# A change to a kernel

A Trainium2 kernel in raw Bass. Each change is traced through the code before it is run; then its result is given, and at the end why.

## The inputs

From the reference program:

~~~python
kernel_name = 'mk_conv_seq_d4_conv_nhwc512_r4_6b8c22'
~~~

The reference program's inputs, by name, type and shape:

~~~text
x: float32 [8, 16, 16, 128]
L0_conv_gn_gamma: float32 [128]
L0_conv_gn_beta: float32 [128]
L0_conv_wq: float32 [128, 128]
L0_conv_bq: float32 [128]
L0_conv_wk: float32 [128, 128]
L0_conv_bk: float32 [128]
L0_conv_wv: float32 [128, 128]
L0_conv_bv: float32 [128]
L1_conv_Wq: float32 [128, 16]
L1_conv_bq: float32 [16]
L1_conv_Wk: float32 [128, 16]
L1_conv_bk: float32 [16]
L1_conv_Wv: float32 [128, 128]
L1_conv_bv: float32 [128]
L1_conv_gamma: float32 [1]
L2_conv_Wb: float32 [128, 16]
L2_conv_Wc: float32 [128, 16]
L2_conv_Wd: float32 [128, 128]
L2_conv_gamma: float32 [1]
L3_conv_w_q: float32 [128, 128]
L3_conv_b_q: float32 [128]
L3_conv_w_k: float32 [128, 128]
L3_conv_b_k: float32 [128]
L3_conv_w_v: float32 [128, 128]
L3_conv_b_v: float32 [128]
L3_conv_w_o: float32 [128, 128]
L3_conv_b_o: float32 [128]
~~~

## The kernel

This version passes the check below. Parts that the changes do not touch are left out, as marked.

~~~python
import numpy as np
import concourse.bass as bass
from concourse import mybir
from contextlib import ExitStack
IMAGES, SIDE, C = 8, 16, 128
TOK = SIDE * SIDE
TILES = TOK // 128
GROUPS = 16
GN_EPS = 1e-3
DQK = C // 8
HEADS, DH = 8, 16
PSIDE = SIDE // 2
PTOK = PSIDE * PSIDE
HKEY = PTOK // HEADS
KEYS = HKEY * HEADS
STRIPS, STRIP = 4, 32
HALVES = HEADS // STRIPS
HTOK = TOK // HEADS
PAIRS = HEADS // 2
BANKS = 8
MASK_ROWS = STRIP // SIDE + 1
# ... lines 22 to 27 stand in the diff
    f = {"ident": np.eye(128), "group_avg": np.kron(np.eye(GROUPS), np.full((C // GROUPS,) * 2, 0.5 * GROUPS / C)),
         "inv_count": np.broadcast_to((1.0 / np.outer(n, n)).reshape(1, PTOK), (128, PTOK))}
    left, right = np.zeros((128, 128)), np.zeros((128, TILES * STRIP))
    rows = np.kron(np.eye(STRIP // SIDE), np.ones((1, SIDE)))
    for s in range(0, 128, STRIP):
        one = s + MASK_ROWS - 1
        left[s:one], left[one] = np.tile(rows, STRIPS), 1.0
        right[s:one], right[one] = np.tile(rows, TILES) * BIG, -BIG
    b = {"mask_left": left, "mask_right": right}
    return {k: v.astype(np.float32) for k, v in f.items()}, {k: v.astype(np.float32) for k, v in b.items()}
def arrange(i):
    def column(v):
        out = np.zeros((128, 1), np.float32)
        out[:v.shape[0], 0] = v
        return out
    def everywhere(v):
# ... lines 44 to 54 stand in the diff
    def in_strips(v):
        return np.tile(np.concatenate([v, np.zeros(STRIP - v.shape[0], np.float32)]), STRIPS).reshape(128, 1)
# ... lines 57 to 63 stand in the diff
         "bq0": column(i["L0_conv_bq"]), "bk0": column(i["L0_conv_bk"]), "bv0": column(i["L0_conv_bv"]),
         "bq1": in_strips(i["L1_conv_bq"]), "bk1": in_strips(i["L1_conv_bk"]), "bv1": column(i["L1_conv_bv"]),
# ... lines 66 to 73 stand in the diff
    ALU, ACT, AX = mybir.AluOpType, mybir.ActivationFunctionType, mybir.AxisListType
    x_v = x.rearrange("b (t a) w c -> (a w) b t c", t=TILES)
    out_v = out.rearrange("b (t a) w c -> b (a w) t c", t=TILES)
    ctx = ExitStack()
    with ctx:
        def sb(name, shape, dt=f32):
            return ctx.enter_context(nc.sbuf_tensor(name, shape, dt))
        def sem(name):
            return ctx.enter_context(nc.semaphore(name))
        CONST_F, CONST_B, W0, W12, W3 = range(5)
        packed = [sb(f"packed{n}", [128, ap.shape[1]], bf16 if n == CONST_B else f32) for n, (ap, _) in enumerate(packs)]
        part = {name: packed[n][:, a:b] for n, (_, where) in enumerate(packs) for name, (a, b) in where.items()}
        ident, group_avg, inv_count = part["ident"], part["group_avg"], part["inv_count"]
        mask_l, mask_r = ([part[m][STRIP * i:STRIP * i + MASK_ROWS, :] for i in range(QUAD)] for m in ("mask_left", "mask_right"))
        x_all = sb("x_all", [128, IMAGES, TILES, C])
        x_in = [x_all[:, g] for g in range(IMAGES)]
        xT = [sb(f"xT{g}", [128, TOK]) for g in range(IMAGES)]
        qT = [sb(f"qT{g}", [128, 2, TOK]) for g in range(IMAGES)]
        qk4 = [[sb(f"qk4_{layer}_{g}", [128, 2, TOK]) for g in range(0, IMAGES, QUAD)] for layer in (1, 2)]
        v = [sb(f"v{g}", [128, TILES, C]) for g in range(IMAGES)]
        prob = [sb(f"prob{g}", [128, TILES, 512]) for g in range(IMAGES)]
        probT = [sb(f"probT{g}", [128, TILES, 512]) for g in range(IMAGES)]
        negmax = [sb(f"negmax{g}", [128, TILES, HEADS]) for g in range(IMAGES)]
        total = [sb(f"total{g}", [128, TILES]) for g in range(IMAGES)]
        inv = [sb(f"inv{g}", [128, TILES, HEADS]) for g in range(IMAGES)]
        stats = sb("stats", [128, IMAGES, 2, 3])
        means = sb("means", [128, IMAGES])
        spread = sb("spread", [128, IMAGES, 2])
        scale_gn, shift_gn = sb("scale_gn", [128, IMAGES]), sb("shift_gn", [128, IMAGES])
        var_gn, neg_half = sb("var_gn", [128, IMAGES]), sb("neg_half", [128, HALF])
        warm, warm_up = sb("warm", [128, 1]), sb("warm_up", [128, TOK], bf16)
        poolT = [sb(f"poolT{i}", [128, 2, PSIDE, PSIDE]) for i in range(IMAGES // 2)]
        kv = [sb(f"kv{i}", [128, 2 * HEADS * KEYS]) for i in range(IMAGES // 2)]
# ... lines 107 to 114 stand in the diff
        steps += [("qk4", 1, 1), ("v", 1, 1), ("scores", 1, 3), ("turn", 1, 2), ("o", 1, 2)]
        steps += [("qk4", 2, 1), ("v", 2, 1), ("pair", 2, 3), ("scores", 2, 2), ("scale", 2, 2), ("probT", 2, 2), ("o", 2, 2)]
        steps += [("pool", 3, 1)]
        due, start = [], 0
        for n, (kind, layer, distance) in enumerate(steps):
            start += distance
            for g in range(IMAGES):
                if kind == "qk4":
                    if g % QUAD == QUAD - 1:
                        due.append((start + g, -n, kind, layer, g - QUAD + 1))
                elif kind != "pair":
# ... lines 126 to 134 stand in the diff
        sequence = [task[2:] for task in sorted(due)]
        sequence.insert(sequence.index(("qk4", 1, 0)), ("setup", 1, 0))
        sequence.insert(sequence.index(("qk", 0, 1)), ("group var", 0, HALF))
# ... lines 138 to 151 stand in the diff
        filled = [sem(f"filled{b}") for b in range(BANKS)]
        drained = [sem(f"drained{b}") for b in range(BANKS)]
        def psum(kind, layer, g=0):
            return bank[place[kind, layer, g] % BANKS]
        def filled_by(kind, layer, g=0):
            return filled[place[kind, layer, g] % BANKS], 1
        def drained_by(kind, layer, g=0):
            return drained[place[kind, layer, g] % BANKS], 1
        def count(kind, layer, g=0):
            return place[kind, layer, g] // BANKS + 1
        def wait_filled(eng, kind, layer, g=0):
            eng.wait_ge(filled[place[kind, layer, g] % BANKS], count(kind, layer, g))
        def wait_drained(eng, kind, layer, g=0):
            eng.wait_ge(drained[place[kind, layer, g] % BANKS], count(kind, layer, g))
        def view(ap, n):
            return ap.rearrange("p (n f) -> p n f", n=n)
        s_packed = [sem(f"packed_loaded{n}") for n in range(len(packs))]
        s_x = [sem(f"x_loaded{g}") for g in range(IMAGES)]
        s_y = sem("y_stored")
        s_warm, s_half, s_zero = sem("warm_up_set"), sem("half_set"), sem("zeros_set")
        s_gated, s_bias = sem("gates_applied"), sem("biases_scaled")
        s_norm, s_moments, s_rstd, s_factors, s_normed = (sem(n) for n in (
# ... lines 174 to 188 stand in the diff
        def _(sp):
# ... lines 190 to 199 stand in the diff
            nc.gpsimd.memset(neg_half[:, :], -0.5).then_inc(s_half, 1)
            for g in range(IMAGES):
                nc.gpsimd.memset(windows[g], 0.0).then_inc(s_windows, 1)
            for i in range(IMAGES // 2):
                nc.gpsimd.memset(vdiag[i][:, :, :, :], 0.0).then_inc(s_zero, 1)
            pool.wait_ge(s_half, 1)
            for n in range(2):
                wait_drained(pool, "group var", 0, n * HALF)
                at = slice(n * HALF, (n + 1) * HALF)
                nc.gpsimd.tensor_tensor(var_gn[:, at], var_gn[:, at], neg_half[:, :], ALU.pow).then_inc(s_rstd, 1)
            pool.wait_ge(s_packed[W12], 16)
            pool.wait_ge(s_packed[W0], 16)
# ... lines 212 to 223 stand in the diff
                    w, p = poolW[g], poolT[g // 2][:, g % 2, :, :]
                    first = g * POOL_STEPS
                    nc.gpsimd.tensor_tensor(w[:, :, :], xi[:, :, 0::2], xi[:, :, 1::2], ALU.add).then_inc(s_pool, 1)
                    pool.wait_ge(s_pool, first + 1)
                    nc.gpsimd.tensor_tensor(w[:, :, 0:PSIDE - 1], w[:, :, 0:PSIDE - 1], xi[:, :, 2::2], ALU.add)\
                        .then_inc(s_pool, 1)
                    pool.wait_ge(s_pool, first + 2)
                    nc.gpsimd.tensor_tensor(p, w[:, 0::2, :], w[:, 1::2, :], ALU.add).then_inc(s_pool, 1)
                    pool.wait_ge(s_pool, first + 3)
# ... lines 233 to 238 stand in the diff
            for g in range(2, IMAGES, 4):
                act.dma_start(x_all[:, g:g + 2], x_v[:, g:g + 2]).then_inc(s_x[g], 16)
            act.dma_start(packed[W12][:, :], packs[W12][0]).then_inc(s_packed[W12], 16)
            act.dma_start(packed[CONST_B][:, :], packs[CONST_B][0]).then_inc(s_packed[CONST_B], 16)
            act.dma_start(packed[W3][:, :], packs[W3][0]).then_inc(s_packed[W3], 16)
            def normalise(g):
                act.wait_ge(s_factors, 2 * (g // HALF + 1))
                raw = view(psum("xT", 0, g - g % 2)[:, :], 2)[:, g % 2, :] if g < HALF else xT[g][:, :]
                nc.scalar.activation(xT[g][:, :], raw, ACT.Identity, bias=shift_gn[:, g:g + 1], scale=scale_gn[:, g:g + 1])\
                    .then_inc(*(drained_by("xT", 0, g - 1) if g < HALF and g % 2 else (s_normed, 1)))
            def values(layer, g):
                wait_filled(act, "v", layer, g)
                nc.scalar.activation(v[g][:, :, :], view(psum("v", layer, g)[:, 0:TOK], TILES), ACT.Copy)\
                    .then_inc(*drained_by("v", layer, g))
            def queries_keys(layer, g):
                for n, kind in enumerate(("q4", "k4")):
                    wait_filled(act, kind, layer, g)
                    to, ps = qk4[layer - 1][g // QUAD][:, n, :], psum(kind, layer, g)[:, 0:TOK]
                    if layer == 1:
                        done = nc.scalar.activation(to, ps, ACT.Relu, bias=part[("bq1", "bk1")[n]])
                    else:
                        done = nc.scalar.activation(to, ps, ACT.Copy)
                    done.then_inc(*drained_by(kind, layer, g))
            def exponentials(layer, g):
                keys = keys_of(layer)
                act.wait_ge(s_max, nth("scores", layer, g))
                for t in range(TILES):
                    last = nc.scalar.activation(prob[g][:, t, 0:keys], psum("scores", layer, g)[:, keys * t:keys * t + keys],
                                                ACT.Exp, bias=negmax[g][:, t, 0:1], accum_out=total[g][:, t:t + 1])
                last.then_inc(*drained_by("scores", layer, g))
# ... lines 269 to 285 stand in the diff
            for g in range(HALF, IMAGES, 2):
                wait_filled(act, "xT", 0, g)
                for n in range(2):
                    last = nc.scalar.activation(xT[g + n][:, :], view(psum("xT", 0, g)[:, :], 2)[:, n, :], ACT.Copy)
                last.then_inc(*drained_by("xT", 0, g))
            for step, layer, g in sequence:
                if step == "norm":
                    normalise(g)
                if step == "qk4":
# ... lines 295 to 299 left out
                if step == "probT":
                    wait_filled(act, "probT", layer, g)
                    keys = TILES * keys_of(layer)
                    nc.scalar.activation(probT[g][:, 0, 0:keys], psum("probT", layer, g)[:, 0:keys], ACT.Copy)\
                        .then_inc(*drained_by("probT", layer, g))
                if step == "q":
                    if g == 0:
                        act.wait_ge(s_bias, 2)
                    queries3(g)
                if step == "vd":
# ... lines 310 to 330 stand in the diff
            def link(ins):
                ins.then_inc(s_norm, 1)
                steps[0] += 1
                dve.wait_ge(s_norm, steps[0])
            def moments(g):
                (wait_filled if g < HALF else wait_drained)(dve, "xT", 0, g - g % 2)
                raw = view(psum("xT", 0, g - g % 2)[:, :], 2)[:, g % 2, :] if g < HALF else xT[g][:, :]
                nc.vector.bn_stats(stats[:, g, :, :], raw).then_inc(s_moments, 1)
            def deviations(g):
                at = slice(g, g + HALF)
# ... lines 341 to 348 left out
                nc.vector.tensor_tensor(spread[:, at, :], spread[:, at, :], stats[:, at, :, 2], ALU.add)\
                    .then_inc(*drained_by("group mean", 0, g))
            def variances(g):
                at = slice(g, g + HALF)
                wait_filled(dve, "group var", 0, g)
                nc.vector.tensor_reduce(out=var_gn[:, at], in_=psum("group var", 0, g)[:, 0:2 * HALF].rearrange("p (g h) -> p g h", h=2),
                                        op=ALU.add, axis=AX.X).then_inc(*drained_by("group var", 0, g))
                dve.wait_ge(s_packed[W0], 16)
                link(nc.vector.tensor_scalar(means[:, at], means[:, at], -1.0, part["gn_gamma"], ALU.mult, ALU.mult))
            def factors(g):
                at = slice(g, g + HALF)
                dve.wait_ge(s_rstd, g // HALF + 1)
                nc.vector.tensor_scalar(scale_gn[:, at], var_gn[:, at], part["gn_gamma"], None, ALU.mult).then_inc(s_factors, 1)
                link(nc.vector.tensor_tensor(shift_gn[:, at], means[:, at], var_gn[:, at], ALU.mult))
                nc.vector.tensor_scalar(shift_gn[:, at], shift_gn[:, at], part["gn_beta"], None, ALU.add).then_inc(s_factors, 1)
            def prepare():
                nc.vector.tensor_scalar(part["bv1"], part["bv1"], part["gamma1"], None, ALU.mult).then_inc(s_bias, 1)
                nc.vector.tensor_scalar(part["bq3"], part["bq3"], float(DH) ** -0.5, None, ALU.mult).then_inc(s_bias, 1)
                dve.wait_ge(s_bias, 2)
            def queries_keys0(g):
# ... lines 369 to 371 left out
                nc.vector.tensor_scalar(qT[g][:, 1, :], ps[:, TOK:], part["bk0"], None, ALU.add).then_inc(*drained_by("qk", 0, g))
            def maxima(layer, g):
                wait_filled(dve, "scores", layer, g)
                nc.vector.tensor_reduce(out=negmax[g][:, :, 0], in_=view(psum("scores", layer, g)[:, 0:TILES * keys_of(layer)], TILES),
                                        op=ALU.max, axis=AX.X, negate=True).then_inc(s_max, 1)
            def scale_prob(layer, g):
                wait_drained(dve, "scores", layer, g)
                nc.vector.reciprocal(inv[g][:, :, 0], total[g][:, :]).then_inc(s_inv, 1)
                dve.wait_ge(s_inv, nth("scale", layer, g))
                p = prob[g][:, :, 0:TOK]
                nc.vector.tensor_tensor(p, p, inv[g][:, :, 0:1].broadcast_to([128, TILES, TOK]), ALU.mult).then_inc(s_scaled, 1)
            def turn_windows(g):
                wait_drained(dve, "scores", 1, g)
                nc.vector.reciprocal(inv[g][:, :, 0], total[g][:, :]).then_inc(s_turn, 1)
                dve.wait_ge(s_turn, TURN_STEPS * g + 1)
                p = prob[g][:, :, 0:STRIP]
                nc.vector.tensor_tensor(p, p, inv[g][:, :, 0:1].broadcast_to([128, TILES, STRIP]), ALU.mult).then_inc(s_turn, 1)
                dve.wait_ge(s_turn, TURN_STEPS * g + 2)
                dve.wait_ge(s_windows, g + 1)
                for s in range(STRIPS):
                    at = slice(STRIP * s, STRIP * s + STRIP)
                    last = nc.vector.transpose(windows[g][at, :, at], p[at])
                last.then_inc(s_turn, 1)
            def update(layer, g):
                wait_filled(dve, "o", layer, g)
                ps = psum("o", layer, g)[:, 0:TOK]
                if layer < 2:
                    last = nc.vector.scalar_tensor_tensor(out=xT[g][:, :], in0=ps, scalar=part[("bv0", "bv1")[layer]],
                                                          in1=xT[g][:, :], op0=ALU.add, op1=ALU.add)
# ... lines 401 to 422 stand in the diff
            moments(HALF)
            variances(0)
            moments(HALF + 1)
            moments(HALF + 2)
            factors(0)
            moments(HALF + 3)
            deviations(HALF)
            variances(HALF)
            factors(HALF)
            for step, layer, g in sequence:
# ... lines 433 to 444 left out
                if step == "kv":
                    if g == 0:
                        dve.wait_ge(s_packed[W3], 16)
                    half = HEADS // 2
                    for k in range(2):
                        wait_filled(dve, f"kv{k}", 3, g)
                        bias = part["bkv3"][:, half * k:half * k + half].unsqueeze(2).broadcast_to([128, half, 2 * PTOK])
                        to = kv[g // 2][:, :].rearrange("p (j c m) -> p c j m", c=HEADS, m=HKEY)[:, half * k:half * k + half, :, :]
# ... lines 453 to 471 stand in the diff
            def begin(kind, layer, g=0):
                b, n = place[kind, layer, g] % BANKS, count(kind, layer, g)
                if n > 1:
                    pe.wait_ge(drained[b], n - 1)
                return bank[b]
            def averages(kind, g, of):
                mm(begin(kind, 0, g)[:, 0:2 * HALF], group_avg, of, start=True, stop=True).then_inc(*filled_by(kind, 0, g))
            def image_ready(layer, g):
                if layer == 0 and g < HALF and g % 2:
                    wait_drained(pe, "xT", 0, g - 1)
# ... lines 482 to 485 left out
            def project(layer, g):
# ... lines 487 to 490 left out
                last.then_inc(*filled_by("qk", layer, g))
            def project4(layer, g):
                for i in range(QUAD):
                    image_ready(layer, g + i)
                for kind in ("q4", "k4"):
# ... lines 496 to 499 left out
                    last.then_inc(*filled_by(kind, layer, g))
            def values(layer, g):
# ... lines 502 to 505 left out
                last.then_inc(*filled_by("v", layer, g))
            def score0(g):
# ... lines 508 to 512 left out
                last.then_inc(*filled_by("scores", 0, g))
            def strip_of(layer, g):
                wait_drained(pe, "q4", layer, g - g % QUAD)
                wait_drained(pe, "k4", layer, g - g % QUAD)
                at = STRIP * (g % QUAD)
                return [qk4[layer - 1][g // QUAD][at:at + DQK, n, :] for n in range(2)]
            def score1(g):
# ... lines 520 to 527 left out
                last.then_inc(*filled_by("scores", 1, g))
            def score2(g):
                parts = [(*strip_of(2, g + i), begin("scores", 2, g + i)) for i in range(2)]
                for t in range(TILES):
                    for i, (q, k, ps) in enumerate(parts):
                        last = mm(ps[:, TOK * t:TOK * t + TOK], q[:, 128 * t:128 * t + 128], k, start=True, stop=True)
                        if t == TILES - 1:
                            last.then_inc(*filled_by("scores", 2, g + i))
            def turn_prob(layer, g):
                ps = begin("probT", layer, g)
                pe.wait_ge(s_scaled, nth("scale", layer, g))
# ... lines 539 to 541 left out
                last.then_inc(*filled_by("probT", layer, g))
            def apply(layer, g):
# ... lines 544 to 546 left out
                else:
                    wait_drained(pe, "probT", layer, g)
# ... lines 549 to 556 left out
                last.then_inc(*filled_by("o", layer, g))
            def keys_values3(g):
                pe.wait_ge(s_pool, (g + 2) * POOL_STEPS)
                half = HEADS // 2
                for k in range(2):
                    ps = begin(f"kv{k}", 3, g)
                    for c in range(half * k, half * k + half):
                        at = 128 * (c % half)
                        last = mm(ps[:, at:at + 2 * PTOK], part["w3kv"][:, 128 * c:128 * c + 128],
                                  poolT[g // 2][:, :, :, :].rearrange("p i h w -> p (i h w)"), start=True, stop=True)
                    last.then_inc(*filled_by(f"kv{k}", 3, g))
            def queries3(g):
                ps = begin("q", 3, g)
                for a in range(HALVES):
                    last = mm(ps[:, TOK * a:TOK * a + TOK], part["w3q"][:, 128 * a:128 * a + 128], xT[g][:, :], start=True, stop=True)
                last.then_inc(*filled_by("q", 3, g))
            def turn_values3(g):
                wait_drained(pe, "kv1", 3, g)
# ... lines 575 to 582 stand in the diff
                wait_drained(pe, "q", 3, g + 1)
                wait_drained(pe, "kv0", 3, g)
                wait_drained(pe, "kv1", 3, g)
                banks = [begin(f"scores{r}", 3, g) for r in range(STRIPS)]
                half = HEADS // TILES
                for i in range(2):
                    for jj in range(half):
                        for t in range(TILES):
                            j = half * t + jj
                            for r in range(STRIPS):
# ... lines 593 to 633 stand in the diff
                    for a in range(HALVES):
                        for t in range(TILES):
                            at = slice(KEYS * t, KEYS * t + KEYS)
                            last = mm(banks[t][:, C * i:C * i + C], o[at, a, :], part["w3o"][at, C * a:C * a + C],
                                      start=False, stop=a == HALVES - 1, skip_group_check=True)
                            if i == 1 and a == HALVES - 1:
                                last.then_inc(*filled_by(f"y{t}", 3, g))
            def turn_images(g):
                pe.wait_ge(s_x[g], 16)
                ps = begin("xT", 0, g)
                for n in range(2 * TILES):
                    last = transpose(ps[:, 128 * n:128 * n + 128], x_in[g + n // TILES][:, n % TILES, :], ident)
                last.then_inc(*filled_by("xT", 0, g))
# ... lines 647 to 659 left out
            pe.wait_ge(s_packed[CONST_F], 16)
# ... lines 661 to 672 left out
            pe.wait_ge(s_packed[W0], 16)
            for step, layer, g in sequence:
# ... lines 675 to 680 left out
                if step == "v":
                    if layer == 1 and g == 0:
                        pe.wait_ge(s_packed[W12], 16)
# ... lines 684 to 687 left out
                if step == "scores" and layer == 1:
                    if g == 0:
                        pe.wait_ge(s_packed[CONST_B], 16)
# ... lines 691 to 695 left out
                if step == "o":
                    apply(layer, g)
                if step in ("q", "kv") and g == 0:
                    pe.wait_ge(s_packed[W3], 16)
                if step == "kv":
                    keys_values3(g)
                if step == "q":
                    queries3(g)
                if step == "vd":
# ... lines 705 to 713 stand in the diff
                    out3(g)
def kernel(**inputs):
    import numpy as _np
    import ml_dtypes as _mld
    import concourse.bacc as _bacc
    from concourse import mybir as _mybir
    from concourse.bass_utils import run_bass_kernel_spmd as _run
    nc = _bacc.Bacc("TRN2", target_bir_lowering=False, num_devices=1)
    inputs = {k: _np.asarray(v) for k, v in inputs.items()}
# ... lines 723 to 725 left out
    for n, group in enumerate(groups):
        where, at = {}, 0
# ... lines 728 to 734 left out
        packs.append((nc.dram_tensor(f"in_pack{n}_dram", a.shape, _mybir.dt.from_np(a.dtype), kind="ExternalInput").ap(), where))
# ... lines 736 to 740 left out
~~~

## The check

Each version is built for the chip and then run in the instruction-level simulator with its race detector on. The run must end, and the outputs must be finite and agree with the reference within bounds. A version can fail by a data race, a semaphore race, a deadlock, NaN or inf, wrong values, a read of memory that it has not written, or a refusal by the build. The simulator fills memory that was never written with NaN and refuses most reads of bytes that still belong to an earlier tile. The race detector takes semaphore waits and drains, with what follows from them, as order. Queue order serves between TensorE's matmuls and transposes, except in the row-tile case below; on another engine it does not order a compute instruction's write after an earlier compute instruction's read, whatever the distance. It also counts as data races, when nothing orders them, two engines on one PSUM bank and 32-partition quadrant, reads included; two matmuls from different row tiles of one tiling mode into one bank and quadrant; and two Pool instructions in which different Q7 cores both read or both write the same 16 partitions, the cores being counted from each operand's start partition. A wait on an engine's compute instruction covers its earlier compute instructions. Most reads of SBUF or PSUM bytes last written under another tensor's name are refused, padding included.

## Change 1, to the kernel above

~~~diff
--- before.py
+++ after.py
@@ -22,6 +22,7 @@
 HALF = IMAGES // 2
 QUAD = STRIPS
 BIG = float(2 ** 100)
+VROW = 1 + DH
 def constants():
     n = np.full(PSIDE, 3.0)
     n[-1] = 2.0
@@ -44,11 +45,14 @@
         return np.broadcast_to(v.reshape(1, -1), (128, v.size))
     def strips(w):
         out = np.zeros((w.shape[0], HEADS, STRIP), np.float32)
-        out[:, :, 0:DH] = w.reshape(-1, HEADS, DH)
+        out[:, :, 1:1 + DH] = w.reshape(-1, HEADS, DH)
         return out.reshape(w.shape[0], HALVES * 128)
-    def pair(k, v):
-        both = np.stack([k.reshape(-1, HEADS, DH), v.reshape(-1, HEADS, DH)], axis=2)
-        return np.repeat(both[:, :, None], STRIPS, axis=2)
+    def pair(k, v, one):
+        out = np.zeros((k.reshape(-1, C).shape[0], HEADS, STRIPS, STRIP), np.float32)
+        out[..., 0] = one
+        out[..., 1:1 + DH] = k.reshape(-1, HEADS, 1, DH)
+        out[:, :, 0:2, VROW:VROW + DH // 2] = v.reshape(-1, HEADS, 2, DH // 2)
+        return out
     def halves(w):
         both = w.reshape(HALVES, 128 // HALVES, C).transpose(1, 0, 2).reshape(128 // HALVES, HALVES * C)
         return np.concatenate([both, both], axis=0)
@@ -57,7 +61,7 @@
     def strip(w):
         return np.concatenate([w, np.zeros((w.shape[0], STRIP - w.shape[1]), np.float32)], axis=1)
     bq3 = strips(i["L3_conv_b_q"].reshape(1, C)).reshape(HALVES, 128)
-    bkv3 = pair(i["L3_conv_b_k"], i["L3_conv_b_v"]).reshape(HEADS, 128).T
+    bkv3 = pair(i["L3_conv_b_k"], i["L3_conv_b_v"], 1.0).reshape(HEADS, 128).T
     return [
         {"w0q": i["L0_conv_wq"], "w0k": i["L0_conv_wk"], "w0v": i["L0_conv_wv"],
          "gn_gamma": column(i["L0_conv_gn_gamma"]), "gn_beta": column(i["L0_conv_gn_beta"]),
@@ -66,8 +70,8 @@
          "gamma1": everywhere(i["L1_conv_gamma"]), "gamma2": everywhere(i["L2_conv_gamma"]), "bq3": bq3.T},
         {"w1q": strip(i["L1_conv_Wq"]), "w1k": strip(i["L1_conv_Wk"]), "w1v": i["L1_conv_Wv"],
          "w2q": strip(i["L2_conv_Wb"]), "w2k": strip(i["L2_conv_Wc"]), "w2v": i["L2_conv_Wd"]},
-        {"w3q": strips(i["L3_conv_w_q"]), "w3o": halves(i["L3_conv_w_o"]), "bo3": everywhere(i["L3_conv_b_o"]), "bkv3": bkv3,
-         "w3kv": pair(i["L3_conv_w_k"], i["L3_conv_w_v"]).reshape(128, HEADS * 128)},
+        {"w3q": strips(i["L3_conv_w_q"]), "w3o": halves(i["L3_conv_w_o"]), "bo3": column(i["L3_conv_b_o"]), "bkv3": bkv3,
+         "w3kv": pair(i["L3_conv_w_k"], i["L3_conv_w_v"], 0.0).reshape(128, HEADS * 128)},
     ]
 def build(nc, x, packs, out):
     f32, bf16 = mybir.dt.float32, mybir.dt.bfloat16
@@ -107,8 +111,12 @@
         vdiag = [sb(f"vdiag{i}", [128, 2 * HEADS, 2, DH]) for i in range(IMAGES // 2)]
         windows = [probT[g][:, 1, 0:TOK].rearrange("p (t q) -> p t q", t=TILES) for g in range(IMAGES)]
         poolW = [prob[g][:, 0, 0:SIDE * PSIDE].rearrange("p (h w) -> p h w", w=PSIDE) for g in range(IMAGES)]
-        q3 = [qT[g][:, :, :].rearrange("p a n -> p (a n)").rearrange("p (j a n) -> p j a n", j=HEADS, a=HALVES) for g in range(IMAGES)]
-        prob3 = [prob[g][:, :, :].rearrange("p a n -> p (a n)").rearrange("p (i r m) -> p i r m", i=HEADS, r=TILES) for g in range(IMAGES)]
+        q3 = [sb(f"q3_{i}", [128, 2, HEADS // TILES, TILES, HALVES, HTOK]) for i in range(IMAGES // 2)]
+        max3 = [sb(f"max3_{i}", [128, STRIPS, HEADS]) for i in range(IMAGES // 2)]
+        max3T = [sb(f"max3T{i}", [STRIPS * HEADS, 128]) for i in range(IMAGES // 2)]
+        ones3 = sb("ones3", [128, TILES, DH])
+        inv3 = [sb(f"inv3_{i}", [128, HEADS, HALVES, HTOK]) for i in range(IMAGES // 2)]
+        xb = [sb(f"xb{g}", [128, TOK]) for g in range(IMAGES)]
         oT, y = [sb(f"oT{i}", [128, HALVES, HEADS, HTOK]) for i in range(IMAGES // 2)], x_in
         bank = [ctx.enter_context(nc.psum_tensor(f"bank{b}", [128, 512], f32)) for b in range(BANKS)]
         steps = [("norm", 0, 0), ("qk", 0, 4), ("v", 0, 3), ("scores", 0, 3), ("scale", 0, 2), ("probT", 0, 3), ("o", 0, 6)]
@@ -126,9 +134,8 @@
                     due.append((start + g, -n, kind, layer, g))
                 elif g % 2:
                     due.append((start + g, -n, kind, layer, g - 1))
-        even = [("pv", 7, 0), ("scores3", 3, 0), ("soft3", 3, 0), ("soft3", 3, 1), ("turn3", 5, 0), ("exp3", 3, 0), ("kv", 1, 0),
-                ("q", 1, 0), ("exp3", 3, 1)]
-        odd = [("y", 8, 0), ("share3", 4, 0), ("turn3", 6, 1), ("share3", 4, 1), ("vd", 2, 0), ("q", 2, 1)]
+        even = [("scores3", 5, 0), ("max3", 5, 0), ("exp3", 7, 0), ("q", 3, 0), ("pv", 7, 0), ("share3", 7, 0), ("q", 3, 1), ("neg", 5, 0)]
+        odd = [("kv", 4, 0), ("share3", 8, 1), ("y", 10, 0), ("vd", 4, 0), ("turn3", 6, 0)]
         for n, (kind, distance, i) in enumerate(even + odd):
             for g in range(0, IMAGES, 2):
                 due.append((start + g + 1 + distance, n - len(even + odd) - len(steps), kind, 3, g + i))
@@ -138,14 +145,13 @@
         order = [("xT", 0, 0), ("xT", 0, 2)]
         order += [("xT", 0, 4), ("group mean", 0, 0), ("xT", 0, 6), ("group var", 0, 0)]
         order += [("group mean", 0, HALF)]
-        parts_of = {"qk4": ("q4", "k4"), "kv": ("kv0", "kv1"), "scores3": tuple(f"scores{r}" for r in range(STRIPS)), "y": ("y0", "y1")}
-        for kind in ("norm", "pair", "scale", "turn", "pool", "setup", "soft3", "exp3", "share3"):
+        parts_of = {"qk4": ("q4", "k4"), "kv": ("kv0", "kv1"), "scores3": tuple(f"scores{r}" for r in range(STRIPS)),
+                    "turn3": tuple(f"probT{n}" for n in range(2 * TILES)), "pv": ("pv", "sum"), "y": ("y0", "y1")}
+        for kind in ("norm", "pair", "scale", "turn", "pool", "setup", "max3", "exp3", "share3"):
             parts_of[kind] = ()
         for step, layer, g in sequence:
             if step == "pair":
                 order += [("scores", layer, g), ("scores", layer, g + 1)]
-            elif step == "turn3":
-                order += [(f"probT{g % 2}", layer, g - g % 2 + i) for i in range(2)]
             elif (step, layer) != ("scores", 2):
                 order += [(kind, layer, g) for kind in parts_of.get(step, (step,))]
         place = {tile: n for n, tile in enumerate(order)}
@@ -174,15 +180,13 @@
             "norm_step", "channel_moments", "inverse_deviations", "norm_factors", "x_normed"))
         s_windows, s_turn = sem("windows_cleared"), sem("window_step")
         s_max, s_inv, s_scaled = (sem(n) for n in ("max_ready", "inv_ready", "prob_scaled"))
-        s_pool = sem("pool_step")
-        s_max3, s_exp3, s_inv3, s_share3 = (sem(n) for n in (
-            "max3_ready", "exp3_ready", "inv3_step", "prob3_scaled"))
+        s_ones = sem("ones_set")
+        s_pool, s_xb = sem("pool_step"), sem("output_bias_added")
+        s_row3, s_inv3, s_oT = (sem(n) for n in ("max3_rows_loaded", "inv3_step", "outputs3_scaled"))
         def nth(step, layer, g):
             return [(s, l, n) for s, l, n in sequence if s == step].index((step, layer, g)) + 1
         def keys_of(layer):
             return STRIP if layer == 1 else TOK
-        def strip_bank(g, r):
-            return f"scores{r}", 3, g - g % 2
         POOL_STEPS, TURN_STEPS = 5, 3
         block = ctx.enter_context(nc.Block())
         @block.sync
@@ -190,10 +194,17 @@
             for g in range(0, IMAGES, 4):
                 sp.dma_start(x_all[:, g:g + 2], x_v[:, g:g + 2]).then_inc(s_x[g], 16)
             sp.dma_start(packed[W0][:, :], packs[W0][0]).then_inc(s_packed[W0], 16)
-            for g in range(IMAGES):
-                for t in range(TILES):
-                    wait_drained(sp, f"y{t}", 3, g - g % 2)
-                sp.dma_start(out_v[g], y[g][:, :, :]).then_inc(s_y, 16)
+            for step, layer, g in sequence:
+                if step == "neg":
+                    wait_drained(sp, "neg", 3, g)
+                    for r in range(STRIPS):
+                        to = q3[g // 2][STRIP * r:STRIP * r + 1, :, :, :, :, :].rearrange("p i j t a n -> p (i j t a n)")
+                        sp.dma_start(to, max3T[g // 2][HEADS * r:HEADS * r + HEADS, :]).then_inc(s_row3, 16)
+                if step == "y":
+                    for t in range(TILES):
+                        wait_drained(sp, f"y{t}", 3, g)
+                    for i in range(2):
+                        sp.dma_start(out_v[g + i], y[g + i][:, :, :]).then_inc(s_y, 16)
             sp.wait_ge(s_y, 16 * IMAGES)
         @block.gpsimd
         def _(pool):
@@ -212,12 +223,6 @@
             for w, gate in (("w1v", "gamma1"), ("w2v", "gamma2")):
                 nc.gpsimd.tensor_scalar(part[w], part[w], part[gate], None, ALU.mult).then_inc(s_gated, 1)
             for step, layer, g in sequence:
-                if step == "share3":
-                    pool.wait_ge(s_inv3, 2 * (g + 1))
-                    for t in range(TILES):
-                        p = view(prob[g][:, t, :], HEADS)
-                        nc.gpsimd.tensor_tensor(p, p, inv[g][:, t, :].unsqueeze(2).broadcast_to([128, HEADS, KEYS]), ALU.mult)\
-                            .then_inc(s_share3, 1)
                 if step == "pool":
                     wait_drained(pool, "o", 2, g)
                     xi = xT[g][:, :].rearrange("p (h w) -> p h w", w=SIDE)
@@ -233,6 +238,9 @@
                     nc.gpsimd.tensor_tensor(p[:, 0:PSIDE - 1, :], p[:, 0:PSIDE - 1, :], w[:, 2::2, :], ALU.add).then_inc(s_pool, 1)
                     pool.wait_ge(s_pool, first + 4)
                     nc.gpsimd.tensor_tensor(p, p, view(inv_count, PSIDE), ALU.mult).then_inc(s_pool, 1)
+                    if g == 0:
+                        pool.wait_ge(s_packed[W3], 16)
+                    nc.gpsimd.tensor_scalar(xb[g][:, :], xT[g][:, :], part["bo3"], 1.0, ALU.add, ALU.mult).then_inc(s_xb, 1)
         @block.scalar
         def _(act):
             act.dma_start(packed[CONST_F][:, :], packs[CONST_F][0]).then_inc(s_packed[CONST_F], 16)
@@ -269,17 +277,18 @@
             def queries3(g):
                 wait_filled(act, "q", 3, g)
                 for a in range(HALVES):
-                    last = nc.scalar.activation(q3[g][:, :, a, :], view(psum("q", 3, g)[:, TOK * a:TOK * a + TOK], HEADS), ACT.Identity,
+                    ps = psum("q", 3, g)[:, TOK * a:TOK * a + TOK].rearrange("p (t j n) -> p t j n", t=TILES, n=HTOK)
+                    last = nc.scalar.activation(q3[g // 2][:, g % 2, :, :, a, :].rearrange("p j t n -> p t j n"), ps, ACT.Identity,
                                                 bias=part["bq3"][:, a:a + 1], scale=float(DH) ** -0.5)
                 last.then_inc(*drained_by("q", 3, g))
             def values3(g):
                 wait_filled(act, "vd", 3, g)
-                ps = psum("vd", 3, g)[:, 0:2 * PAIRS * STRIP].rearrange("p (i e) -> p i e", e=STRIP)
-                vd = vdiag[g // 2][:, :, :, :].rearrange("p (i two) c e -> p i two c e", two=2)
+                ps = psum("vd", 3, g)[:, :].rearrange("p (i s e) -> p i s e", s=2, e=STRIP)
+                vd = vdiag[g // 2][:, :, :, :].rearrange("p (i two) c (s e) -> p i two c s e", two=2, s=2)
                 for c2 in range(2):
                     for odd in range(2):
-                        last = nc.scalar.activation(vd[KEYS * c2:KEYS * c2 + KEYS, :, odd, c2, :],
-                                                    ps[KEYS * odd:KEYS * odd + KEYS, :, DH:], ACT.Copy)
+                        last = nc.scalar.activation(vd[KEYS * c2:KEYS * c2 + KEYS, :, odd, c2, :, :],
+                                                    ps[KEYS * odd:KEYS * odd + KEYS, :, :, VROW:VROW + DH // 2], ACT.Copy)
                 last.then_inc(*drained_by("vd", 3, g))
             act.wait_ge(s_packed[CONST_F], 16)
             nc.scalar.activation(warm[:, :], ident[:, 0:1], ACT.Exp)
@@ -310,21 +319,20 @@
                     if g == 0:
                         act.wait_ge(s_zero, IMAGES // 2)
                     values3(g)
+                if step == "neg":
+                    wait_filled(act, "neg", 3, g)
+                    nc.scalar.activation(max3T[g // 2][:, :], psum("neg", 3, g)[0:STRIPS * HEADS, 0:128], ACT.Copy)\
+                        .then_inc(*drained_by("neg", 3, g))
                 if step == "exp3":
-                    for r2 in range(TILES):
-                        wait_drained(act, *strip_bank(g, TILES * (g % 2) + r2))
-                    nc.scalar.activation(prob[g][:, :, :], prob[g][:, :, :], ACT.Exp).then_inc(s_exp3, 1)
-                if step == "turn3":
-                    rp = g % 2
-                    for i in (g - rp, g - rp + 1):
-                        wait_filled(act, f"probT{rp}", 3, i)
-                        nc.scalar.activation(probT[i][:, rp, :], psum(f"probT{rp}", 3, i)[:, :], ACT.Copy)\
-                            .then_inc(*drained_by(f"probT{rp}", 3, i))
-                if step == "pv":
-                    wait_filled(act, "pv", 3, g)
-                    nc.scalar.activation(oT[g // 2][:, :, :, :].rearrange("p a j n -> p j a n"),
-                                         psum("pv", 3, g)[:, :].rearrange("p (j a n) -> p j a n", a=HALVES, n=HTOK), ACT.Copy)\
-                        .then_inc(*drained_by("pv", 3, g))
+                    for n in range(2 * TILES):
+                        wait_filled(act, f"probT{n}", 3, g)
+                        nc.scalar.activation(probT[g + n // TILES][:, n % TILES, :], psum(f"probT{n}", 3, g)[:, :], ACT.Exp)\
+                            .then_inc(*drained_by(f"probT{n}", 3, g))
+                if step == "y":
+                    for t in range(TILES):
+                        wait_filled(act, f"y{t}", 3, g)
+                        nc.scalar.activation(x_all[:, g:g + 2, t, :], view(psum(f"y{t}", 3, g)[:, 0:2 * C], 2), ACT.Copy)\
+                            .then_inc(*drained_by(f"y{t}", 3, g))
         @block.vector
         def _(dve):
             steps = [0]
@@ -401,22 +409,37 @@
                 else:
                     last = nc.vector.tensor_tensor(xT[g][:, :], ps, xT[g][:, :], ALU.add)
                 last.then_inc(*drained_by("o", layer, g))
-            def soft3(g, r2):
-                tile = strip_bank(g, TILES * (g % 2) + r2)
-                wait_filled(dve, *tile)
-                s3 = view(psum(*tile)[:, :], HEADS)
-                nc.vector.tensor_reduce(out=negmax[g][:, r2, :], in_=s3, op=ALU.max, axis=AX.X, negate=True).then_inc(s_max3, 1)
-                dve.wait_ge(s_max3, TILES * g + r2 + 1)
-                nc.vector.tensor_tensor(prob3[g][:, :, r2, :], s3,
-                                        negmax[g][:, r2, :].unsqueeze(2).broadcast_to([128, HEADS, KEYS]), ALU.add)\
-                    .then_inc(*drained_by(*tile))
-            def sums3(g):
-                dve.wait_ge(s_exp3, g + 1)
-                nc.vector.tensor_reduce(out=inv[g][:, :, :], in_=prob[g][:, :, :].rearrange("p t (c m) -> p t c m", c=HEADS),
-                                        op=ALU.add, axis=AX.X).then_inc(s_inv3, 1)
-                dve.wait_ge(s_inv3, 2 * g + 1)
-                nc.vector.reciprocal(inv[g][:, :, :], inv[g][:, :, :]).then_inc(s_inv3, 1)
+            def maxima3(g):
+                for r in range(STRIPS):
+                    wait_filled(dve, f"scores{r}", 3, g)
+                    nc.vector.tensor_reduce(out=max3[g // 2][:, r, :], in_=view(psum(f"scores{r}", 3, g)[:, :], HEADS), op=ALU.max,
+                                            axis=AX.X, negate=True).then_inc(*drained_by(f"scores{r}", 3, g))
+            def share3(g, i):
+                half = HEADS // TILES
+                at = slice(TOK * i, TOK * i + TOK)
+                if i == 0:
+                    wait_filled(dve, "sum", 3, g)
+                    wait_filled(dve, "pv", 3, g)
+                to = inv3[g // 2][:, half * i:half * i + half, :, :]
+                done = nc.vector.reciprocal(to.rearrange("p j a n -> p (j a n)"), psum("sum", 3, g)[:, at])
+                if i == 0:
+                    done.then_inc(s_inv3, 1)
+                else:
+                    done.then_inc(*drained_by("sum", 3, g))
+                dve.wait_ge(s_inv3, g // 2 + 1)
+                if i == 1:
+                    wait_drained(dve, "sum", 3, g)
+                last = nc.vector.tensor_tensor(oT[g // 2][:, :, half * i:half * i + half, :].rearrange("p a j n -> p j a n"),
+                                               psum("pv", 3, g)[:, at].rearrange("p (j a n) -> p j a n", a=HALVES, n=HTOK), to, ALU.mult)
+                if i == 0:
+                    last.then_inc(s_oT, 1)
+                else:
+                    last.then_inc(*drained_by("pv", 3, g))
             nc.vector.memset(warm_up[:, :], 0.0).then_inc(s_warm, 1)
+            nc.vector.memset(ones3[:, :, :], 0.0).then_inc(s_ones, 1)
+            dve.wait_ge(s_ones, 1)
+            for c in range(TILES):
+                nc.vector.memset(ones3[KEYS * c:KEYS * c + KEYS, c, :], 1.0).then_inc(s_ones, 1)
             for g in range(HALF):
                 moments(g)
             deviations(0)
@@ -453,19 +476,10 @@
                         nc.vector.tensor_tensor(to, psum(f"kv{k}", 3, g)[:, :].rearrange("p (c j m) -> p c j m", c=half, m=HKEY),
                                                 bias.rearrange("p c (j m) -> p c j m", m=HKEY), ALU.add)\
                             .then_inc(*drained_by(f"kv{k}", 3, g))
-                if step == "soft3":
-                    for r2 in range(TILES):
-                        soft3(g, r2)
+                if step == "max3":
+                    maxima3(g)
                 if step == "share3":
-                    sums3(g)
-                if step == "y":
-                    if g == 0:
-                        dve.wait_ge(s_packed[W3], 16)
-                    for t in range(TILES):
-                        wait_filled(dve, f"y{t}", 3, g)
-                        nc.vector.tensor_tensor(x_all[:, g:g + 2, t, :], view(psum(f"y{t}", 3, g)[:, 0:2 * C], 2),
-                                                part["bo3"].unsqueeze(1).broadcast_to([128, 2, C]), ALU.add)\
-                            .then_inc(*drained_by(f"y{t}", 3, g))
+                    share3(g - g % 2, g % 2)
         @block.tensor
         def _(pe):
             mm, transpose = nc.tensor.matmul, nc.tensor.transpose
@@ -575,8 +589,8 @@
                 wait_drained(pe, "kv0", 3, g)
                 ps = begin("vd", 3, g)
                 for i in range(2 * PAIRS):
-                    last = transpose(ps[:, STRIP * i:STRIP * i + STRIP], kv[g // 2][0:STRIP, 128 * i:128 * i + 128],
-                                     ident[0:STRIP, 0:STRIP])
+                    last = transpose(ps[:, 2 * STRIP * i:2 * STRIP * i + 2 * STRIP], kv[g // 2][0:2 * STRIP, 128 * i:128 * i + 128],
+                                     ident[0:2 * STRIP, 0:2 * STRIP])
                 last.then_inc(*filled_by("vd", 3, g))
             def scores3(g):
                 wait_drained(pe, "q", 3, g)
@@ -593,41 +607,62 @@
                                 at = slice(STRIP * r, STRIP * r + STRIP)
                                 to = banks[r][KEYS * t:KEYS * t + KEYS, KEYS * (half * i + jj):KEYS * (half * i + jj) + KEYS]
                                 key = KEYS * (HEADS * i + j)
-                                last = mm(to, q3[g + i][at, j, :, :].rearrange("p a n -> p (a n)"), kv[g // 2][at, key:key + KEYS],
+                                last = mm(to, q3[g // 2][at, i, jj, t, :, :].rearrange("p a n -> p (a n)"), kv[g // 2][at, key:key + KEYS],
                                           start=True, stop=True)
                                 if i == 1 and jj == half - 1 and t == TILES - 1:
                                     last.then_inc(*filled_by(f"scores{r}", 3, g))
-            def turn_prob3(g, rp):
-                pair = g - g % 2
-                pe.wait_ge(s_share3, TILES * (pair + rp) + g % 2 + 1)
-                ps = begin(f"probT{rp}", 3, g)
+            def turn_max3(g):
+                for r in range(STRIPS):
+                    wait_drained(pe, f"scores{r}", 3, g)
+                transpose(begin("neg", 3, g)[0:STRIPS * HEADS, 0:128], max3[g // 2][:, :, :].rearrange("p r j -> p (r j)"), ident)\
+                    .then_inc(*filled_by("neg", 3, g))
+            def shifted3(g):
+                pe.wait_ge(s_row3, 16 * STRIPS * (g // 2 + 1))
+                banks = [begin(f"probT{n}", 3, g) for n in range(2 * TILES)]
                 half = HEADS // TILES
-                for jj in range(half):
-                    last = transpose(ps[:, 128 * jj:128 * jj + 128],
-                                     prob3[pair + rp][:, half * (g % 2) + jj, :, :].rearrange("p r m -> p (r m)"), ident)
-                last.then_inc(*filled_by(f"probT{rp}", 3, g))
+                for second in range(2):
+                    for j in range(HEADS):
+                        for r in ((0, 1, 2, 3) if second else (1, 0, 3, 2)):
+                            i, rp, r2 = (r + second) % 2, r // 2, r % 2
+                            at = slice(STRIP * r, STRIP * r + STRIP)
+                            key = KEYS * (HEADS * i + j)
+                            last = mm(banks[TILES * i + rp][KEYS * r2:KEYS * r2 + KEYS, KEYS * j:KEYS * j + KEYS],
+                                      kv[g // 2][at, key:key + KEYS], q3[g // 2][at, i, j % half, j // half, :, :].rearrange("p a n -> p (a n)"),
+                                      start=True, stop=True)
+                            if second and j == HEADS - 1:
+                                last.then_inc(*filled_by(f"probT{TILES * i + rp}", 3, g))
             def apply3(g):
                 wait_drained(pe, "vd", 3, g)
-                for rp in range(TILES):
-                    for i in range(2):
-                        wait_drained(pe, f"probT{rp}", 3, g + i)
+                pe.wait_ge(s_ones, 1 + TILES)
+                for n in range(2 * TILES):
+                    wait_drained(pe, f"probT{n}", 3, g)
                 ps = begin("pv", 3, g)
                 half = HEADS // TILES
                 for i in range(2):
                     for jj in range(half):
                         for t in range(TILES):
                             for rp in range(TILES):
-                                strip, at, to = KEYS * t + STRIP * rp, 128 * jj + KEYS * t, KEYS * (half * i + jj)
+                                strip, at, to = KEYS * t + STRIP * rp, KEYS * (half * t + jj), KEYS * (half * i + jj)
                                 last = mm(ps[strip:strip + STRIP, to:to + KEYS],
                                           vdiag[g // 2][:, HEADS * i + half * t + jj, :, :].rearrange("p c e -> p (c e)"),
                                           probT[g + i][:, rp, at:at + KEYS], start=True, stop=True)
                 last.then_inc(*filled_by("pv", 3, g))
+                ps = begin("sum", 3, g)
+                for i in range(2):
+                    for t in range(TILES):
+                        for rp in range(TILES):
+                            strip = KEYS * t + STRIP * rp
+                            last = mm(ps[strip:strip + STRIP, TOK * i:TOK * i + TOK], ones3[:, :, :].rearrange("p c e -> p (c e)"),
+                                      probT[g + i][:, rp, TOK * t:TOK * t + TOK], start=True, stop=True)
+                last.then_inc(*filled_by("sum", 3, g))
             def out3(g):
                 wait_drained(pe, "pv", 3, g)
+                pe.wait_ge(s_oT, g // 2 + 1)
+                pe.wait_ge(s_xb, g + 2)
                 banks = [begin(f"y{t}", 3, g) for t in range(TILES)]
                 for i in range(2):
                     for t in range(TILES):
-                        mm(banks[t][:, C * i:C * i + C], xT[g + i][:, 128 * t:128 * t + 128], ident, start=True, stop=False,
+                        mm(banks[t][:, C * i:C * i + C], xb[g + i][:, 128 * t:128 * t + 128], ident, start=True, stop=False,
                            skip_group_check=True)
                     half = HEADS // TILES
                     o = oT[g // 2][:, :, half * i:half * i + half, :].rearrange("p a j n -> p a (j n)")
@@ -705,9 +740,10 @@
                     turn_values3(g)
                 if step == "scores3":
                     scores3(g)
+                if step == "neg":
+                    turn_max3(g)
                 if step == "turn3":
-                    for i in range(2):
-                        turn_prob3(g - g % 2 + i, g % 2)
+                    shifted3(g)
                 if step == "pv":
                     apply3(g)
                 if step == "y":
~~~

### Trace

1. Hunks in order.
- `VROW` = 17.
- `strips` puts q in strip rows 1..16. `pair` puts `one` in row 0, k in rows 1..16, and v halves in rows 17..24 of strips 0 and 1.
- `bkv3` and `w3kv` follow `pair`; `bo3` becomes a column.
- New SBUF: `q3`, `max3`, `max3T`, `ones3`, `inv3`, `xb`.
- New layer-3 schedule and PSUM tiles `neg`, `probT0..3`, `sum`.
- New semaphores `s_ones`, `s_xb`, `s_row3`, `s_oT`.
- SP: four DMAs `max3T` to `q3` per pair; stores per pair.
- Pool: `share3` removed, `xb` added.
- ACT: new q and vd views, `neg` copy, Exp from PSUM, `y` copy.
- DVE: `maxima3`, `share3`, `ones3` memsets.
- PE: 64-row transposes, `turn_max3`, `shifted3`, sum matmuls, `out3` reads `xb`.

2. Space per partition. KEYS=64, HTOK=32, HALVES=2. New: `q3` 16 KiB, `inv3` 8, `xb` 8, `max3T` 2, the rest under 1: about 35 KiB. Old: `x_all`, `xT`, `qk4`, `v`, `vdiag`, `oT` 8 each, `qT` and `kv` 16 each, `prob` and `probT` 32 each, `poolT` 2, packs and small tensors about 13: about 159. The total of about 194 KiB lies under the roughly 208 usable KiB in the Trainium skill, "SBUF — State Buffer".

3. Schedule, with T counted from `start`. Pair g: q(g), q(g+1) at g+4; kv, vd at g+5; scores3, max3, neg at g+6; turn3 at g+7; exp3, pv, share3(0) at g+8; share3(1) at g+9; y at g+11. Layer 2: o at g−1, probT at g−3, scale at g−5.

4. `q` now precedes `kv`, whose `s_pool` wait used to cover `xT`, and PE `queries3` shows no wait on `o`. Is `xT[g]` read before `update(2,g)`?
- q0, q1 at T4: probT(2,6) at T3 runs `pe.wait_ge(s_scaled, nth("scale", layer, g))` for scale(2,6), a DVE step at T1, after update(2,1) at T0.
- q2, q3 at T6: vd(0) at T5 runs `wait_drained(pe, "kv1", 3, g)`, a DVE increment at T5, after update(2,3) at T2.
- q4..q7 at T8 and T10: vd(2) at T7 waits on DVE after update(2,7) at T6.
A wait on a compute instruction covers the engine's earlier compute instructions, so all eight reads are ordered.

5. Can `begin` wait on a drain that comes later? Tile n reuses the bank of tile n−8. Number probT(0) as 0..3.
- Before that, scores(0) reuse q0, q1, o(2,5), probT(2,7); probT(0) reuse scores3, q2, q3, neg0. All are drained at earlier steps.
- scores(2) are 4..7; q4=8 needs exp3(0), sorted ahead of q (n=2 against 3). pv0=9, sum0=10, q5=11, neg2=12, kv 13 and 14, vd 15.
- probT(2)=16..19 needs pv0 and sum0, drained by share3(1) at T9, sorted ahead of turn3.
- T11: kv 29 and 30, y(0) 31 and 32, vd6=33 needs pv2=25, drained by share3(1) earlier in T11.
- Last: probT(6)=47..50 needs pv4=42, drained earlier in T13; pv6=51, sum6=52, y(4), y(6) reuse finished tiles.
SP order is neg0, neg2, neg4, y0, neg6, y2, y4, y6, the same as on ACT. No cycle forms.

6. The DMA into `q3`. The scores bank r has partitions (t a n) and column groups (i jj), so `max3T` row 8r+(i jj) holds 128 values (t a n). Eight rows give 1024 elements in the order `(i j t a n)` of `to`. The source is [8,128] and the destination [1,1024]; the Trainium skill does not say whether unequal shapes are accepted.
Does it overwrite rows still being read? `wait_drained(sp, "neg", 3, g)` follows ACT's copy, which follows the transpose, which follows `wait_drained(pe, f"scores{r}")` for all four r. That chain also covers ACT's earlier write of `q3`, since `scores3` waited on both q tiles.

7. `s_row3` is shared by all pairs. The Trainium skill, "DMA: Bandwidth & Descriptors", warns that a later DMA can fill an earlier one's count. The waits are 64, 128, 192, 256. Pair 2's DMAs need neg(2), which PE issues at T8, behind the wait for 64 in `shifted3(0)` at T7. The same holds for each later pair, so only a pair's own four DMAs can complete its count.

8. Row tiles in `shifted3`. With second=0: r=1 writes bank 2 at partition 64, r=0 bank 0 at 0, r=3 bank 3 at 64, r=2 bank 1 at 0. With second=1: r=0 writes bank 2 at 0, r=1 bank 0 at 64, r=2 bank 3 at 0, r=3 bank 1 at 64. Each bank and quadrant has a single row tile. Each `filled` increments once, at j=7 of the second pass, after that bank's first-pass matmuls. Columns end at 64·8=512. Nothing accumulates, so `start=True` clearing bits costs nothing.

9. Values. In the first scores q row 0 is zero (weight and bias), and q rows 17..31 are zero against v in k rows 17..24. After the DMA, k row 0 equals 1 and q row 0 equals −max, so Exp sees score minus max. The vd transposes fill 8×64=512 columns as (i s e); `VROW:VROW + DH // 2` of strip s lands at d=8s+e. `apply3` reads columns `KEYS * (half * t + jj)`, matching `KEYS * j` with `j % half, j // half`. Partitions 64·r2+key meet block c=r2 of `vdiag` and `ones3`. The `sum` tile has column 256i+64jj and strip 64t+32rp, the layout of `pv`. Each sum contains a term near 1, so the reciprocal is finite. `xT` has channels on partitions, which suits the column `bo3`.

10. `share3`. For i=0, both fills are awaited, and the reciprocal is followed by `dve.wait_ge(s_inv3, g // 2 + 1)`, values 1..4. For i=1, `wait_drained(dve, "sum", 3, g)` guards the read of `inv3`. The multiply has one PSUM input. `out3` waits on drained `pv` and on `s_oT`. Only DVE touches these two banks between fill and drain.

11. Remaining writers and readers.
- `ones3`: `dve.wait_ge(s_ones, 1)` separates the overlapping memsets; PE waits for 3.
- `xb`: Pool has waited on drained o(2,g) and `s_packed[W3]`; all operands are SBUF from partition 0, so no Q7 core crosses into another's partitions. `s_pool` keeps 5 increments per image. `pe.wait_ge(s_xb, g + 2)` reaches 8 at g=6.
- Exp writes `probT` after a PE fill later than o(2,g), its last reader.
- ACT's write of `x_all` follows a PE fill later than `turn_images`; the stores wait on both y drains, and `s_y` still ends at 128.
- The removed blocks take `s_max3`, `s_exp3` and `s_share3` with both their ends; DVE's `kv` keeps its own W3 wait.

12. Weighing. No race, cycle, unwritten read or index error was found. The riskiest new access is the read of the DMA-written `q3` row in `shifted3`, closed by `pe.wait_ge(s_row3, 16 * STRIPS * (g // 2 + 1))` with PE's order in step 7; next is the earlier read of `xT`, closed in step 4. The open point is the builder's handling of the unequal DMA shapes. The version should pass.

Verdict before the run: it passes the check (chance of passing: 77 in 100).

### Result

The version passed the check.

## Why change 1 passed

A near version failed with a data race:

~~~text
RaceCondition: Serialization hazard (Pool instruction with Q7 core 0 writing SBUF partitions 64-79 then Pool instruction with Q7 core 4 writing SBUF partitions 64-79): the earlier instruction is Pool instruction #20 and engine Pool is only synchronized with Pool instructions through #18 when the current instruction issues; two Q7 cores both reading, or both writing, the same 16 SBUF partitions at the same time can corrupt data and hang the Pool engine (seen on trn2 hardware). Make the Pool engine wait for the earlier instruction's completion before it issues the current one.
Earlier instruction:
[cut]
~~~

From that version to this one:

~~~diff
--- before.py
+++ after.py
@@ -181,6 +181,7 @@
         s_windows, s_turn = sem("windows_cleared"), sem("window_step")
         s_max, s_inv, s_scaled = (sem(n) for n in ("max_ready", "inv_ready", "prob_scaled"))
+        s_ones = sem("ones_set")
         s_pool, s_xb = sem("pool_step"), sem("output_bias_added")
-        s_max3, s_row3, s_inv3, s_oT = (sem(n) for n in ("max3_ready", "max3_rows_loaded", "inv3_step", "outputs3_scaled"))
+        s_row3, s_inv3, s_oT = (sem(n) for n in ("max3_rows_loaded", "inv3_step", "outputs3_scaled"))
         def nth(step, layer, g):
             return [(s, l, n) for s, l, n in sequence if s == step].index((step, layer, g)) + 1
@@ -213,8 +214,4 @@
             for i in range(IMAGES // 2):
                 nc.gpsimd.memset(vdiag[i][:, :, :, :], 0.0).then_inc(s_zero, 1)
-            nc.gpsimd.memset(ones3[:, :, :], 0.0).then_inc(s_zero, 1)
-            pool.wait_ge(s_zero, IMAGES // 2 + 1)
-            for c in range(TILES):
-                nc.gpsimd.memset(ones3[KEYS * c:KEYS * c + KEYS, c, :], 1.0).then_inc(s_zero, 1)
             pool.wait_ge(s_half, 1)
             for n in range(2):
@@ -440,4 +437,8 @@
                     last.then_inc(*drained_by("pv", 3, g))
             nc.vector.memset(warm_up[:, :], 0.0).then_inc(s_warm, 1)
+            nc.vector.memset(ones3[:, :, :], 0.0).then_inc(s_ones, 1)
+            dve.wait_ge(s_ones, 1)
+            for c in range(TILES):
+                nc.vector.memset(ones3[KEYS * c:KEYS * c + KEYS, c, :], 1.0).then_inc(s_ones, 1)
             for g in range(HALF):
                 moments(g)
@@ -633,4 +634,5 @@
             def apply3(g):
                 wait_drained(pe, "vd", 3, g)
+                pe.wait_ge(s_ones, 1 + TILES)
                 for n in range(2 * TILES):
                     wait_drained(pe, f"probT{n}", 3, g)
~~~

The delicate place was `ones3`, whose second block of ones starts at partition `KEYS * c` = 64.

In the near version Pool wrote it with `nc.gpsimd.memset(ones3[KEYS * c:KEYS * c + KEYS, c, :], 1.0)`. The rule comes from the message and the check's description: Q7 cores are counted from the operand's start partition, and two Pool instructions may not have different cores writing the same 16 partitions unordered. With c=1, core 0 writes partitions 64-79, so this memset is likely #20. `pool.wait_ge(s_zero, IMAGES // 2 + 1)` covered only the zero fill, likely #18. The later instruction starts at partition 0, so core 4 writes 64-79. It is likely the `ALU.pow` write of `var_gn`, before which nothing waited for the memset. The tensors differ; the hazard lies in the shared partitions and is real on trn2.

The passing version moves the three memsets to `nc.vector.memset`, where no Q7 core is involved. `dve.wait_ge(s_ones, 1)` orders the ones after the zero fill, and `pe.wait_ge(s_ones, 1 + TILES)` holds the `sum` matmuls until all 3 increments have arrived. The `ALU.pow` line remains, protected because every printed Pool operand now starts at partition 0, so each core keeps its own partitions. A chip run of either version: not run.

The trace in hindsight. Step 11 decided it: it closed `ones3` with `dve.wait_ge(s_ones, 1)` and PE's wait for 3, and checked start partitions for Pool's `xb`. It did not say that placing the partition-64 memset on DVE is what avoids the Q7 hazard.

Step 11's "its last reader" for `probT` rested on left-out lines of `apply`. Step 4 assumed the DVE dispatch of `update` and `scale_prob`, also left out.

The result settles step 6's doubt, the [8,128] to [1,1024] DMA, for the build and the simulator. It also confirms that step 2's roughly 194 KiB fits. The chip is not run.

To carry over. When a change adds a fill or compute on a partition slice that does not start at 0, check which engine runs it. On Pool, count the Q7 cores from the slice's start and look for a wait on its completion before the next Pool instruction in which another core writes the same 16 partitions, even in another tensor.
